# A change to a kernel

A Trainium2 kernel in raw Bass. Each change is traced through the code before it is run; then its result is given, and at the end why.

## The inputs

From the reference program:

~~~python
kernel_name = 'mk_seq_preln_d2_jaxref_r8_522aa0'
~~~

The reference program's inputs, by name, type and shape:

~~~text
L0_attn_encodings: float32 [32, 256, 128]
L0_attn_attn_W: float32 [128, 384]
L0_attn_attn_b: float32 [384]
L0_attn_out_W: float32 [128, 128]
L0_attn_out_b: float32 [128]
L0_ffn_gate: float32 [128, 8]
L0_ffn_W1: float32 [8, 128, 256]
L0_ffn_b1: float32 [8, 256]
L0_ffn_W2: float32 [8, 256, 128]
L0_ffn_b2: float32 [8, 128]
L1_attn_qkv_w: float32 [128, 384]
L1_attn_qkv_b: float32 [384]
L1_attn_out_w: float32 [128, 128]
L1_attn_out_b: float32 [128]
L1_ffn_gate_kernel: float32 [128, 8]
L1_ffn_w0_kernel: float32 [8, 128, 256]
L1_ffn_w1_kernel: float32 [8, 128, 256]
L1_ffn_wo_kernel: float32 [8, 256, 128]
~~~

## The kernel

This version passes the check below. Parts that the changes do not touch are left out, as marked.

~~~python
from contextlib import ExitStack
import concourse.bass as bass
from concourse import mybir
ALU = mybir.AluOpType
ACT = mybir.ActivationFunctionType
AX = mybir.AxisListType
F32 = mybir.dt.float32
F32R = mybir.dt.float32r
BF16 = mybir.dt.bfloat16
U32 = mybir.dt.uint32
I32 = mybir.dt.int32
P = 128
D = 128
SEQ = 256
TILES = SEQ // P
HEADS = 16
HD = D // HEADS
GROUPS = 4
SLOTS = HEADS // GROUPS
EXPERTS = 8
HID = 256
CHUNKS = HID // P
EPS = 1e-5
SCALE = float(HD) ** -0.5
FILL = -10000.0
FLOOR = -FILL / SCALE
NEG = -1e30
RING = 3
VG, VC = 137, 32
VW = GROUPS * VG
ATTN_SLOTS = 12
UNITS = 3 * GROUPS
PICKS = 2
GRANULE = 256
TOKENS = 32 * SEQ
EARLY = 26
GRANULES = 72
GRANULES_A = -((8 * 255 - EARLY * 512) // GRANULE)
GRANULES_B = GRANULES - GRANULES_A
UNROLL = 12
STRIDE = GRANULE + TOKENS
ROW = D + 2
SPILL = EXPERTS * STRIDE
TURN_AT = ({(3, 4): 0, (3, 8): 1, (4, 1): 2, (4, 4): 3, (4, 7): 4, (4, 10): 5, (5, 1): 6, (5, 4): 7, (5, 7): 8, (5, 10): 9,
# ... lines 45 to 47 left out
LAST_STATIC = 17
FILL_AT = 19
STOP = 60
ADD_AT = {69: 0, 70: 1, 72: 2, 74: 3, 75: 4, 76: 5}
EARLY_DONE = (EARLY * 512 + 8 * 255) // GRANULE
RAMP_AT = {(0, 8): 68, (0, 9): 69, (0, 10): 70, (0, 11): 71, (1, 1): 72, (1, 3): 73, (1, 6): 74, (1, 7): 75, (1, 9): 76}
class Batch:
    def __init__(self, least, loop, count, unroll=RING):
        self.exists = least >= 0 and least < count
        self.past = least >= count
        self.least = min(least, count - 1) if loop is None else least
        self.number = self.least if loop is None else loop * unroll + least
        self.ring = self.least % RING
        self.turn = self.least // RING if loop is None else loop * (unroll // RING) + least // RING
        self.pair = self.least % 2
        self.six = self.least % UNROLL
        self.sixth = self.least // UNROLL if loop is None else loop + least // UNROLL
def pipeline(eng, count, deepest, slots, work, also=None, unroll=RING, done=0, static=0, stop=None, until=None, begin=None):
    stop = stop or count
    first = max(deepest, static)
    while (stop - first) % unroll:
        first += 1
    for i in range(done, first):
        for slot in range(slots):
            work(lambda back, i=i: Batch(i - back, None, count, unroll), slot)
            if begin:
                begin(i, slot)
    with eng.Fori(0, (stop - first) // unroll) as loop:
        for u in range(unroll):
            for slot in range(slots):
                work(lambda back, u=u: Batch(first + u - back, loop, count, unroll), slot)
    for i in range(stop, until or count + deepest):
        for slot in range(slots):
            work(lambda back, i=i: Batch(i - back, None, count, unroll), slot)
            if also:
                also(i, slot)
def run(eng, count, blocks, last):
    for layer, (attention, prepare, table, feed_forward) in enumerate(blocks):
        turns = TURN_AT[layer]
        def with_attention(i, slot):
            step = i - count - layer
            if step == 2 and slot >= 9:
                for k in range(3 * (slot - 9), min(3 * (slot - 8), EXPERTS)):
                    prepare(0, k)
            if layer and step == 3 and slot >= 8:
                for k in range(2 * (slot - 8), 2 * (slot - 7)):
                    prepare(1, k)
            table(step, slot)
            if (step, slot) in turns:
                feed_forward(lambda back: Batch(turns[(step, slot)] - back, None, GRANULES, UNROLL), 0)
        def shifted(at, slot):
            attention(at, slot)
        def after_combine(at, slot):
            attention(lambda back: at(back + 1), slot, at(0))
        def with_experts(i, slot):
            if layer and i in ADD_AT:
                last(ADD_AT[i])
        def with_last_experts(i, slot):
            if (i, slot) in RAMP_AT:
                blocks[0][3](lambda back: Batch(RAMP_AT[(i, slot)] - back, None, GRANULES, UNROLL), 0)
        pipeline(eng, count, 8 + layer, ATTN_SLOTS, after_combine if layer else shifted, with_attention, begin=with_last_experts if layer else None)
        pipeline(eng, GRANULES, 8, 1, feed_forward, with_experts, unroll=UNROLL, done=len(turns), static=LAST_STATIC + 1, stop=STOP, until=None if layer else min(RAMP_AT.values()))
    for part in range(len(ADD_AT), count // 4):
        last(part)
def build(nc, w, x_dram, out_dram):
    BATCHES = x_dram.shape[0]
    with ExitStack() as ctx:
        def sb(name, shape, dt=F32):
            return ctx.enter_context(nc.sbuf_tensor(name, shape, dt))
        def sem(name):
            return ctx.enter_context(nc.semaphore(name))
        X = sb("X", [P, BATCHES * TILES, D])
        kz = sb("kz", [P, RING, HEADS, SEQ], F32R)
        q_stack = sb("q_stack", [P, RING, GROUPS, SEQ], F32R)
        halves = sb("halves", [P, RING, 4, SEQ], F32R)
        probs = sb("probs", [P, GROUPS, SLOTS, 3 * P])
        v_pad = sb("v_pad", [P, RING, TILES, VW])
        xn = sb("xn", [P, TILES, D])
# ... lines 126 to 138 left out
        c_fill = sb("c_fill", [P, RING, TILES, HEADS])
        c_u = sb("c_u", [P, RING, TILES * SLOTS, GROUPS, HD + 1])
        o_rows = sb("o_rows", [P, 2, SEQ])
        o_sum = sb("o_sum", [P, TILES * SLOTS, GROUPS, HD + 1])
        o_rden = sb("o_rden", [P, TILES * SLOTS * GROUPS])
        o_norm = sb("o_norm", [P, TILES, D])
        o_t = sb("o_t", [P, SEQ])
# ... lines 146 to 191 left out
        q_flat = q_stack[:, :, :, :].rearrange("p a b c -> p (a b c)")
        k_flat = halves[:, :, :, :].rearrange("p a b c -> p (a b c)")
        s_flat = up_part[:, :, :].rearrange("p e h -> p (e h)")
        z_flat = kz[:, :, :, :].rearrange("p a b c -> p (a b c)")
        p_flat = probs[:, :, :, :].rearrange("p a b c -> p (a b c)")
        d_flat = w_down[:, :, :, :].rearrange("p e c d -> p (e c d)")
        b_up_flat = b_up[:, :, :].rearrange("p e c -> p (e c)")
        def region(at, *shape):
            n = 1
            for a in shape:
                n *= a
            names = "abc"[:len(shape)]
            return p_flat[:, at:at + n].rearrange("p (" + " ".join(names) + ") -> p " + " ".join(names), **{k: a for k, a in zip(names, shape)})
# ... lines 205 to 213 left out
        def space(flat, at, *shape):
            n = 1
            for a in shape:
                n *= a
            return flat[:, at:at + n] if len(shape) == 1 else flat[:, at:at + n].rearrange("p (a b) -> p a b", a=shape[0])
        rows_dram = nc.dram_tensor("rows_dram", [SPILL + GRANULE, ROW], F32, kind="Internal").ap()
        back_dram = nc.dram_tensor("back_dram", [PICKS * TOKENS, D], F32, kind="Internal").ap()
        back_view = [back_dram[s * TOKENS:(s + 1) * TOKENS, :].rearrange("(p n) d -> p n d", p=P) for s in range(PICKS)]
        def turned_hi(b):
            return halves[:, RING - 1, b.pair, :]
        def turned_lo(b):
            return halves[:, RING - 1, 2 + b.pair, :]
        def up_flat(k, part):
            return (q_flat[:, SEQ * GROUPS:], s_flat)[part]
        def wide_ups(b, k):
            first, second = BW[b.pair]
            return ps[:, first:second + 1, k * HID:(k + 1) * HID]
        def both_ups(part):
            return z_flat[:, part * 2 * EXPERTS * HID:(part + 1) * 2 * EXPERTS * HID]
        def up_w(layer, k, part, e):
            if layer:
                return both_ups(part)[:, (2 * e + k) * HID:(2 * e + k + 1) * HID]
            return up_flat(k, part)[:, e * HID:(e + 1) * HID]
        def up_raw(k, e):
            return (raw_b if k else raw_up)[:, e, :]
        ps = ctx.enter_context(nc.psum_tensor("ps", [P, 8, 512], F32))
        BS, BT, BO, BA, BR = (0, 1, 6), (2, 3), 4, 5, 7
        BU, BH, BX, BY = ((2, 3), (4, 1)), 0, 6, (1, 7)
        BW, BHS = ((2, 3), (0, 1)), (BH, 4)
        LG, PO = slice(SEQ, SEQ + 16), slice(496, 512)
        names = """ln_mv rstd_ok xn_ok t_ps xt_hi_ok xt_lo_ok qk_ps qk_hi_ok qk_lo_ok
            v_ps v_ok s_ps s_max m_ok mt_ps m_rep st_ps p_exp p_sel pv_ok o_rows_ok ot_ps o_norm_ok
            t2_ps o_t_ok y_ps x_ok u_ps c_ok cu_ok os_ok b_ok st_ok ag_ok nm_ok rd_ok""".split()
        S = {n: sem("a_" + n) for n in names + ["r_ok"]}
        rnames = """shift_ok xn_ok t_ps rt_ok lg_ps lg_ok top_ok pick_ok pick_f_ok hot_ok taken_ok next_ok
            odds_ok sum_ok id_ok g_ok tail_ok pos_ps place_ok row_ok""".split()
        R = {n: sem("r_" + n) for n in rnames}
        fnames = "t_ps xh_ok xl_ok up_ps silu_ok h_ok ht_ps ht_ok y_ps raw_ok y_ok".split()
        F = {n: sem("f_" + n) for n in fnames}
        rows_sent = [sem(f"rows_sent{r}") for r in range(RING)]
        written = [sem(f"written{r}") for r in range(RING)]
        xs_in = [sem(f"xs_in{r}") for r in range(UNROLL)]
        y_in, combined, filled, b_in = sem("y_in"), sem("combined"), sem("filled"), sem("b_in")
        count_ps, table_ok, tab, spare_ok, lanes_ok = sem("count_ps"), sem("table_ok"), sem("tab"), sem("spare_ok"), sem("lanes_ok")
        taken_zero, starts_ok, spare_zero = sem("taken_zero"), sem("starts_ok"), sem("spare_zero")
        last_in = [sem(f"last_in{r}") for r in range(4)]
        last_a, last_ok, y_first = sem("last_a"), sem("last_ok"), sem("y_first")
        stacks_in = [sem(f"stacks_in{r}") for r in range(RING)]
        x_first, x_rest = sem("x_first"), sem("x_rest")
        w_attn = [sem("w_attn0"), sem("w_attn1")]
        w_raw_in = [sem("w_raw_in0"), sem("w_raw_in1")]
        w_gate_in, w_ffn_in, w_split = sem("w_gate_in"), sem("w_ffn_in"), sem("w_split")
        up_in, up2_in, up_hi, up_split = sem("up_in"), sem("up2_in"), sem("up_hi"), sem("up_split")
        masks_ok, consts_dve, kz_ok = sem("masks_ok"), sem("consts_dve"), sem("kz_ok")
        kz_zero, causal_ok, no_floor = sem("kz_zero"), sem("causal_ok"), sem("no_floor")
        b_v_wide, b_v_ps, b_out_ok = sem("b_v_wide"), sem("b_v_ps"), sem("b_out_ok")
        dve_chain, pool_chain = sem("dve_chain"), sem("pool_chain")
        pool_passed, dve_passed, sp_passed = sem("pool_passed"), sem("dve_passed"), sem("sp_passed")
        stored = sem("stored")
        block = ctx.enter_context(nc.Block())
        def after(eng, s, b, per, count, base):
            if b.exists:
                eng.wait_ge(s, b.number * per + (base * per + count))
            elif b.past:
                eng.wait_ge(s, b.number * per + (base * per + per))
        STACK_DMAS = 3 * SLOTS + 3
        def stacks_done(eng, b, layer):
            if b.exists:
                eng.wait_ge(stacks_in[b.ring], (b.turn + (layer * TURNS[b.ring] + 1)) * (16 * STACK_DMAS))
        def after_norms(eng, s, first, second, layer):
            done = layer * (BATCHES + LAG) + 1
            if first.exists:
                eng.wait_ge(s, first.number + done)
            elif second.exists:
                eng.wait_ge(s, second.number + LAG + done)
            else:
                eng.wait_ge(s, first.number + done)
        def tiles(b):
            return X[:, bass.ds(b.number * TILES, TILES), :]
        def one_tile(b, t):
            return X[:, b.number * TILES + t, :]
        def v_view(r, kt, n):
            return v_pad[:, r, kt, :].rearrange("p (g x) -> p g x", g=GROUPS)[:, :, 0:SLOTS * VC]\
                .rearrange("p g (c y) -> p g c y", c=SLOTS)[:, :, :, 0:n]
        TURNS = [(BATCHES - r + RING - 1) // RING for r in range(RING)]
        FIRST = 4
        X_PARTS = ((4, 8), (8, 16), (16, 24), (24, BATCHES))
        TAB = (20, 20)
        LAG = 5
        def turns_before(b, layer):
            return b.turn + layer * TURNS[b.ring]
        def xs_turn(b, layer):
            return b.sixth + layer * ((GRANULES - b.six + UNROLL - 1) // UNROLL)
        def granule_turn(b, layer):
            return b.turn + layer * (GRANULES // RING)
        x_view = x_dram.rearrange("b (t p) d -> p (b t) d", p=P)
        out_view = out_dram.rearrange("b (t p) d -> p (b t) d", p=P)
        @block.sync
        def _(sp):
            sp.dma_start(X[:, 0:FIRST * TILES, :], x_view[:, 0:FIRST * TILES, :]).then_inc(x_first, 16)
            for layer in range(2):
                sp.dma_start(w_raw[:, layer, :, :], w["qkv_w"][layer]).then_inc(w_raw_in[layer], 16)
                sp.dma_start(b_qk[:, layer, :], w["qk_b"][layer]).then_inc(w_attn[layer], 16)
                sp.dma_start(b_v[:, layer:layer + 1], w["v_b"][layer]).then_inc(w_attn[layer], 16)
                sp.dma_start(w_out[:, layer, :], w["out_w"][layer]).then_inc(w_attn[layer], 16)
                sp.dma_start(b_out[:, layer, :], w["out_b"][layer].partition_broadcast(P)).then_inc(w_attn[layer], 16)
            for layer in range(2):
                sp.dma_start(gate_raw[:, layer, :], w["gate"][layer]).then_inc(w_gate_in, 16)
            sp.dma_start(b_up[:, :, :], w["b1"]).then_inc(w_gate_in, 16)
            def load_up(dst, up, signal):
                sp.dma_start(dst[:, :, :], up.rearrange("e d h -> d e h")).then_inc(signal, 16)
            def load_down(layer):
                sp.dma_start(w_down[:, :, :, :], w["down"][layer].rearrange("e (c p) d -> p e c d", p=P)).then_inc(w_ffn_in, 16)
            def load_later(step):
                if step < len(X_PARTS):
                    part = slice(X_PARTS[step][0] * TILES, X_PARTS[step][1] * TILES)
                    sp.dma_start(X[:, part, :], x_view[:, part, :]).then_inc(x_rest, 16)
                if step == len(X_PARTS):
                    sp.wait_ge(w_split, 2)
                    load_up(raw_up, w["up"][0][0], up_in)
                    load_down(0)
            def early_rows_written(layer):
                for r in range(RING):
                    sp.wait_ge(written[r], 32 * ((GRANULES // RING) * layer + (EARLY_DONE - r + RING - 1) // RING))
            def sp_queries(b, part):
                sp.dma_start(q_stack[32 * part:32 * part + 32, b.ring, :, :].bitcast(F32), halves[:, b.ring, 2 * (part == 1), :].bitcast(F32))\
                  .then_inc(stacks_in[b.ring], 16)
            for layer in range(2):
                base = layer * BATCHES
                def step(at, slot):
                    b = at(0)
                    if layer and b.exists:
                        if b.least == 0:
                            early_rows_written(0)
                        if b.least == RING:
                            sp.wait_ge(F["raw_ok"], GRANULES)
                            load_up(raw_up, w["up"][1][0], up_in)
                            sp.wait_ge(F["y_ps"], GRANULES)
                            load_down(1)
                            for r in range(RING):
                                sp.wait_ge(written[r], 32 * (GRANULES // RING))
                        after(sp, combined, at(1), 1, 1, 0)
                        sp.sem_inc(sp_passed)
                        if b.least == 0:
                            sp.wait_ge(table_ok, 1)
                        for s in range(PICKS):
                            sp.dma_start(y_back[:, s, :, :], back_view[s][:, bass.ds(b.number * TILES, TILES), :]).then_inc(y_in, 16)
                    b = at(layer)
                    at_ring = at(RING + layer)
                    if b.exists:
                        after(sp, S["qk_hi_ok"], b, 1, 1, base)
                        after(sp, S["st_ps"], at_ring, UNITS, UNITS, base)
                        if layer == 0 and b.least < RING:
                            sp.wait_ge(kz_zero, b.least + 1)
                        if layer and b.least == 1:
                            sp.wait_ge(F["up_ps"], GRANULES)
                        for part in (0, 1, 2):
                            if part == 2:
                                sp_queries(b, 0)
                                sp_queries(b, 2)
                                after(sp, S["qk_lo_ok"], b, 1, 1, base)
                                sp_queries(b, 1)
                            for c in range(SLOTS):
                                row = 32 * part + HD * c
                                dst = kz[row:row + HD, b.ring, :, :].rearrange("p (g c) t -> p g c t", c=SLOTS)[:, :, c, :]
                                sp.dma_start(dst.bitcast(F32), halves[32 * c:32 * c + 32, b.ring, 1 + 2 * (part == 2), :].bitcast(F32))\
                                  .then_inc(stacks_in[b.ring], 16)
                        if layer == 0 and b.least <= len(X_PARTS):
                            load_later(b.least)
                pipeline(sp, BATCHES, 4 + layer, 1, step)
                sp.wait_ge(S["pv_ok"], BATCHES * GROUPS * (layer + 1))
                if layer:
                    sp.dma_start(raw_b, w["up"][1][1].rearrange("e d h -> d e h")).then_inc(up2_in, 16)
                sp.wait_ge(table_ok, 2 * layer + 1)
                for r in range(RING):
                    sp.wait_ge(rows_sent[r], 64 * (TURNS[r] * layer + (EARLY - r + RING - 1) // RING))
                def granule(at, slot):
                    b = at(0)
                    if b.exists:
                        back = at(UNROLL)
                        if layer == 0 and b.least == 4:
                            sp.wait_ge(up_split, EXPERTS)
                            sp.dma_start(b_down, w["b2"].rearrange("e d -> (e d)").partition_broadcast(P)).then_inc(b_in, 16)
                        if b.least == FILL_AT + 4:
                            for r in range(RING):
                                sp.wait_ge(rows_sent[r], 64 * TURNS[r] * (layer + 1))
                            sp.wait_ge(filled, 16 * (1 + EXPERTS * (layer + 1)))
                            sp.wait_ge(table_ok, 2 * layer + 2)
                        if back.exists:
                            sp.wait_ge(written[back.ring], (granule_turn(back, layer) + 1) * 32)
                            sp.sem_inc(sp_passed)
                            after(sp, F["t_ps"], back, 1, 1, layer * GRANULES)
                            sp.sem_inc(sp_passed)
                        base_row = sp.value_load(tables[0:1, 0, bass.ds(b.number, 1)], min_val=0, max_val=SPILL)
                        sp.dma_start(xs[:, b.six, :, :], rows_dram[bass.ds(base_row, GRANULE), :].rearrange("(p t) c -> p t c", t=TILES)).then_inc(xs_in[b.six], 16)
                        if b.least in range(FILL_AT, FILL_AT + 4):
                            if b.least == FILL_AT:
                                sp.wait_ge(spare_ok, layer + 1)
                                if layer == 0:
                                    sp.dma_start(rows_dram[SPILL:SPILL + GRANULE, :].rearrange("(p t) c -> p t c", t=TILES), spare[:, :, :]).then_inc(filled, 16)
                                sp.wait_ge(starts_ok, layer + 1)
                            for k in (2 * (b.least - FILL_AT), 2 * (b.least - FILL_AT) + 1):
                                at_row = sp.value_load(starts[0:1, k:k + 1], min_val=0, max_val=SPILL)
                                sp.dma_start(rows_dram[bass.ds(at_row, GRANULE), :].rearrange("(p t) c -> p t c", t=TILES), spare[:, :, :]).then_inc(filled, 16)
                pipeline(sp, GRANULES, UNROLL, 1, granule, unroll=UNROLL, static=LAST_STATIC + 1)
            def load_results(i):
                for s in range(PICKS):
                    sp.dma_start(back4[i % 4][:, s, :, :], back_view[s][:, i * 4 * TILES:(i + 1) * 4 * TILES, :]).then_inc(last_in[i % 4], 16)
            def store_rows(i):
                sp.wait_ge(last_ok, i + 1)
                sp.dma_start(out_view[:, i * 4 * TILES:(i + 1) * 4 * TILES, :], X[:, i * 4 * TILES:(i + 1) * 4 * TILES, :]).then_inc(stored, 16)
# ... lines 425 to 439 left out
        def _(pool):
            done = [0]
            def link(ins):
                done[0] += 1
                ins.then_inc(pool_chain, 1)
                pool.wait_ge(pool_chain, done[0])
            nc.gpsimd.memset(kz[0:96, 0, :, :].bitcast(F32), 0.0).then_inc(kz_zero, 1)
            nc.gpsimd.memset(minus_half[:, :, :], -0.5)
            link(nc.gpsimd.memset(ident[:, :], 0.0))
# ... lines 449 to 481 left out
            def parts(layer):
                base = layer * BATCHES
                def rstd_of(b, late):
                    after_norms(pool, S["ln_mv"], b, late, layer)
                    nc.gpsimd.tensor_tensor(rstd[:, :, :], var_eps[:, :, :], minus_half[:, :, :], ALU.pow).then_inc(S["r_ok"], 1)
                    if b.exists:
                        after_norms(pool, S["r_ok"], b, late, layer)
                        pool.sem_inc(pool_passed)
                        for t in range(TILES):
                            ins = nc.gpsimd.tensor_scalar(x_shift[:, t:t + 1], mv[:, 0, t, 0:1], -1.0, rstd[:, 0, t:t + 1], ALU.mult, ALU.mult)
                        ins.then_inc(S["rstd_ok"], 1)
                    if late.exists:
                        if not b.exists:
                            after_norms(pool, S["r_ok"], b, late, layer)
                            pool.sem_inc(pool_passed)
                        for t in range(TILES):
                            ins = nc.gpsimd.tensor_scalar(row_shift[:, t:t + 1], mv[:, 1, t, 0:1], -1.0, rstd[:, 1, t:t + 1], ALU.mult, ALU.mult)
                        ins.then_inc(R["shift_ok"], 1)
                def row_ids(b):
                    after(pool, R["xn_ok"], b, 1, 1, base)
                    pool.sem_inc(pool_passed)
                    number = x_row[:, b.ring, :, :, D + 1].bitcast(I32)
                    if b.least == 0:
                        ins = nc.gpsimd.iota(number, pattern=[[TOKENS, PICKS], [1, TILES]], base=0, channel_multiplier=TILES * BATCHES)
                    else:
                        ins = nc.gpsimd.tensor_scalar(number, x_row[:, (b.ring + RING - 1) % RING, :, :, D + 1].bitcast(I32), TILES, None, ALU.add)
                    ins.then_inc(R["id_ok"], 1)
                def send_row(b, k):
                    if k == 0:
                        after(pool, R["row_ok"], b, 1, 1, base)
                        after(pool, R["tail_ok"], b, 1, 1, base)
                        after(pool, R["id_ok"], b, 1, 1, base)
                        pool.sem_inc(pool_passed)
                    s, t = k // TILES, k % TILES
                    nc.gpsimd.indirect_dma_start(out=rows_dram, out_offset=bass.IndirectOffsetOnAxis(ap=row_at[:, b.ring, s, t:t + 1], axis=0),
                                                 in_=x_row[:, b.ring, s, t, :], in_offset=None).then_inc(rows_sent[b.ring], 16)
                def select_unit(b, g, kind):
                    after(pool, S["p_exp"], b, UNITS, 3 * g + kind + 1, base)
                    pool.sem_inc(pool_passed)
                    view = probs[:, g, :, (kind - 1) * SEQ:(kind - 1) * SEQ + P]
                    nc.gpsimd.affine_select(out=view, in_=view, compare_op=ALU.is_ge, fill=0.0, base=0,
                                            pattern=[[0, SLOTS], [1, P]], channel_multiplier=-1).then_inc(S["p_sel"], 1)
                def attention(at, slot, ahead=None):
                    b0, b2, b3, b4, b5, b6, b7 = at(0), at(2), at(3), at(4), at(5), at(6), at(7)
# ... lines 526 to 534 left out
                    if slot == 7 and ahead and ahead.exists:
                        for s in range(PICKS):
                            if s == 0:
                                after(pool, y_in, ahead, 32, 32, 0)
                            else:
                                after(pool, y_first, ahead, 1, 1, 0)
                            pool.sem_inc(pool_passed)
                            nc.gpsimd.tensor_tensor(tiles(ahead), tiles(ahead), y_back[:, s, :, :], ALU.add).then_inc((y_first, combined)[s], 1)
                    if slot == 2 and b4.exists and layer == 0:
                        after(pool, S["rd_ok"], b4, 1, 1, base)
                        nc.gpsimd.tensor_tensor(o_norm[:, :, :].rearrange("p t (h r) -> p (t h) r", r=HD), o_sum[:, :, :, :].rearrange("p a g r -> p (a g) r")[:, :, 0:HD],
                                                o_rden[:, :].unsqueeze(2).broadcast_to([P, TILES * HEADS, HD]), ALU.mult).then_inc(S["o_norm_ok"], 1)
                    if slot == 2 and b0.exists:
                        after(pool, S["xn_ok"], b0, 1, 1, base)
                        if b0.least == 0 and layer == 0:
                            pool.wait_ge(b_out_ok, 2)
                        pool.sem_inc(pool_passed)
                        nc.gpsimd.tensor_tensor(tiles(b0), tiles(b0), b_out[:, layer, :].unsqueeze(1).broadcast_to([P, TILES, D]),
                                                ALU.add).then_inc(S["b_ok"], 1)
                        if layer == 0 and b0.least < RING - 1:
                            nc.gpsimd.memset(kz[0:96, b0.least + 1, :, :].bitcast(F32), 0.0).then_inc(kz_zero, 1)
                def feed_forward(at, slot):
                    b = at(5)
                    if b.exists:
                        after(pool, F["y_ok"], b, 1, 1, layer * GRANULES)
                        pool.sem_inc(pool_passed)
                        for t in range(TILES):
                            nc.gpsimd.indirect_dma_start(out=back_dram, out_offset=bass.IndirectOffsetOnAxis(ap=xs[:, b.six, t, D + 1:D + 2].bitcast(U32), axis=0),
                                                         in_=y_row[:, b.ring, t, :], in_offset=None,
                                                         bounds_check=PICKS * TOKENS - 1, oob_is_err=False).then_inc(written[b.ring], 16)
                def table(step, slot):
                    if step == 6 and slot == 2:
                        pool.wait_ge(rows_sent[RING - 1], 64 * TURNS[RING - 1] * (layer + 1))
                        nc.gpsimd.memset(spare[:, :, :], 0.0).then_inc(spare_zero, 1)
                        pool.wait_ge(spare_zero, layer + 1)
                        nc.gpsimd.memset(spare[:, :, D + 1:D + 2], 1.0).then_inc(spare_ok, 1)
# ... lines 571 to 573 left out
        def _(act):
            act.wait_ge(consts_dve, 1)
            act.wait_ge(masks_ok, 2)
            def key_ones(r):
                nc.scalar.activation(kz[96:P, r, :, :], one_rows[96:P, :].unsqueeze(2).broadcast_to([32, HEADS, SEQ]), ACT.Copy).then_inc(kz_ok, 1)
            key_ones(0)
            def norm_t_hi(b, base):
                after(act, S["t_ps"], b, 1, 1, base)
                nc.scalar.activation(xt_hi[:, b.ring, :], ps[:, BA, 0:SEQ], ACT.Copy).then_inc(S["xt_hi_ok"], 1)
            def parts(layer):
                base = layer * BATCHES
                def attention(at, slot, ahead=None):
                    b0, b1, b2, b3, b4, b5, b6 = (at(i) for i in range(7))
                    b, u = (b2, slot - 9) if slot >= 9 else (b3, slot + 3)
                    if b.exists:
                        g, kind = u // 3, u % 3
                        if layer and b.least == 0 and u == 0:
                            for r in range(RING):
                                act.wait_ge(written[r], 32 * (GRANULES // RING))
                        after(act, S["st_ps"], b, UNITS, u + 1, base)
                        p = at(3) if slot >= 9 else at(4)
                        if kind == 0:
                            after(act, S["pv_ok"], p, GROUPS, g + 1, base)
                        dst = (probs[:, g, 0:2, 0:SEQ], probs[:, g, 2:4, 0:SEQ], probs[:, g, :, SEQ:3 * P])[kind]
                        nc.scalar.activation(dst, ps[:, BT[u % 2], :].rearrange("p (c q) -> p c q", q=SEQ if kind < 2 else P), ACT.Exp, scale=SCALE)\
                          .then_inc(S["p_exp"], 1)
                    if slot == 1 and b0.exists:
                        after(act, S["rstd_ok"], b0, 1, 1, base)
                        after(act, S["t_ps"], b1, 1, 1, base)
                        for t in range(TILES):
                            ins = nc.scalar.activation(xn[:, t, :], X[:, b0.number * TILES + t, :], ACT.Identity, bias=x_shift[:, t:t + 1], scale=rstd[:, 0, t:t + 1])
                        ins.then_inc(S["xn_ok"], 1)
                    if slot == 0 and b4.exists:
                        after(act, S["pv_ok"], b4, GROUPS, GROUPS, base)
                        after(act, S["ot_ps"], at(5), 1, 1, base)
                        nc.scalar.activation(o_rows[:, :, :].rearrange("p a t -> p (a t)"), ps[:, BO, :], ACT.Copy)\
                          .then_inc(S["o_rows_ok"], 1)
                    if slot == 1 and b1.exists:
                        after(act, S["v_ps"], b1, 1, 1, base)
                        after(act, S["pv_ok"], b4, GROUPS, GROUPS, base)
                        for t in range(TILES):
                            ins = nc.scalar.activation(v_view(b1.ring, t, HD), ps[:, BA, t * P:(t + 1) * P].rearrange("p (g c r) -> p g c r", g=GROUPS, c=SLOTS), ACT.Copy)
                        ins.then_inc(S["v_ok"], 1)
                    if slot == 5 and b4.exists:
                        after(act, S["t2_ps"], b4, 1, 1, base)
                        nc.scalar.activation(o_t[:, :], ps[:, BR, 0:SEQ], ACT.Copy).then_inc(S["o_t_ok"], 1)
                    if slot == 3 and b0.exists:
                        norm_t_hi(b0, base)
                    if slot == 4 and b5.exists:
                        after(act, R["shift_ok"], b5, 1, 1, base)
                        past = at(5 + RING)
                        if past.exists:
                            act.wait_ge(rows_sent[past.ring], (turns_before(past, layer) + 1) * 64)
                        elif layer and b5.least < RING:
                            act.wait_ge(rows_sent[b5.ring], TURNS[b5.ring] * 64)
                        if layer and b5.least == RING - 1:
                            act.wait_ge(filled, 16 * (1 + EXPERTS))
                        for t in range(TILES):
                            ins = nc.scalar.activation(x_row[:, b5.ring, :, t, 0:D], one_tile(b5, t).unsqueeze(1).broadcast_to([P, PICKS, D]), ACT.Identity, bias=row_shift[:, t:t + 1], scale=rstd[:, 1, t:t + 1])
                        ins.then_inc(R["xn_ok"], 1)
                    if slot == 5 and b0.exists:
                        if b0.least == 0:
                            act.wait_ge(w_attn[layer], 64)
                        after(act, S["qk_ps"], b0, 1, 1, base)
                        stacks_done(act, at(RING), layer)
                        for t in range(2):
                            ins = nc.scalar.activation(halves[:, b0.ring, t, :], ps[:, BA, t * SEQ:(t + 1) * SEQ], ACT.Identity, bias=b_qk[:, layer, t:t + 1])
                        ins.then_inc(S["qk_hi_ok"], 1)
                        if layer == 0 and b0.least < RING - 1:
                            key_ones(b0.least + 1)
                    if slot == 7 and b2.exists:
                        after(act, S["mt_ps"], b2, 1, 1, base)
                        after(act, S["s_ps"], b2, UNITS, UNITS, base)
                        nc.scalar.activation(q_stack[96:P, b2.ring, :, :], ps[96:P, BA, 0:SEQ].unsqueeze(1).broadcast_to([32, GROUPS, SEQ]), ACT.Copy)\
                          .then_inc(S["m_rep"], 1)
                        if layer == 0:
                            after(act, S["cu_ok"], at(2 + RING), 1, 1, base)
                            nc.scalar.activation(c_fill[:, b2.ring, :, :], neg_m[:, b2.ring, :, :, 0], ACT.Exp, bias=fill_bias[:, :], scale=SCALE)\
                              .then_inc(S["c_ok"], 1)
                    if slot == 10 and b5.exists:
                        after(act, R["t_ps"], b5, 1, 1, base)
                        after(act, R["lg_ps"], b6, 1, 1, base)
                        nc.scalar.activation(rt[:, :], ps[:, BR, 0:SEQ], ACT.Copy).then_inc(R["rt_ok"], 1)
                    if slot == 4 and b6.exists:
                        after(act, R["top_ok"], b6, 1, 1, base)
                        after(act, R["tail_ok"], at(7), 1, 1, base)
                        for t in range(TILES):
                            ins = nc.scalar.activation(odds[:, t, 0:1], top[:, t, 0:1], ACT.Exp, scale=-1.0, bias=top[:, t, 1:2])
                        ins.then_inc(R["odds_ok"], 1)
                fbase = layer * GRANULES
                def feed_forward(at, slot):
                    b1, b2, b3, b4, b5 = (at(i) for i in range(1, 6))
                    if b1.exists:
                        after(act, F["t_ps"], b1, 1, 1, fbase)
                        after(act, F["up_ps"], at(3), 1, 1, fbase)
                        if b1.least == 0:
                            act.wait_ge(stacks_in[RING - 1], 16 * STACK_DMAS * TURNS[RING - 1] * (layer + 1))
                        nc.scalar.activation(turned_hi(b1), ps[:, BX, 0:SEQ], ACT.Copy).then_inc(F["xh_ok"], 1)
                    if b5.exists:
                        after(act, *((F["y_ps"] if layer else F["raw_ok"]), b5, 1, 1, 0 if layer == 0 else fbase))
                        past = at(8)
                        if past.exists:
                            act.wait_ge(written[past.ring], (granule_turn(past, layer) + 1) * 32)
                        elif layer and b5.least < RING:
                            act.wait_ge(written[b5.ring], 32 * (GRANULES // RING))
                        for t in range(TILES):
                            ins = nc.scalar.activation(y_row[:, b5.ring, t, :], ps[:, BY[layer], t * D:(t + 1) * D], ACT.Copy, scale=xs[:, b5.six, t, D:D + 1])
                        ins.then_inc(F["y_ok"], 1)
                    if layer and b2.exists:
                        after(act, F["up_ps"], b2, 1, 1, fbase)
# ... lines 684 to 698 left out
                def prepare(k, e):
                    if e == 0 and k == 0:
                        act.wait_ge(S["st_ps"], BATCHES * UNITS * (layer + 1))
                        act.wait_ge(up_in, 16 * (layer + 1))
                    if e == 0 and k == 1:
                        act.wait_ge(up2_in, 16)
                    nc.scalar.activation(up_w(layer, k, 0, e), up_raw(k, e), ACT.Copy).then_inc(up_hi, 1)
# ... lines 706 to 708 left out
        def _(pe):
# ... lines 710 to 714 left out
            def parts(layer):
                base = layer * BATCHES
                def turn_norm(b):
                    after(pe, S["xn_ok"], b, 1, 1, base)
                    if b.least == 0 and layer == 0:
                        pe.wait_ge(masks_ok, 1)
                    for t in range(TILES):
                        ins = nc.tensor.transpose(ps[:, BA, t * P:(t + 1) * P], xn[:, t, :], ident[:, :])
                    ins.then_inc(S["t_ps"], 1)
                def attention(at, slot, ahead=None):
                    b0, b1, b2, b3, b4, b5, b6, b7 = (at(i) for i in range(8))
                    b, u = (b1, slot - 6) if slot >= 6 else (b2, slot + 6)
                    if b.exists:
# ... lines 728 to 733 left out
                        if u >= 3:
                            after(pe, S["s_max"], b, UNITS, u - 2, base)
                        else:
                            after(pe, S["s_max"], at(2), UNITS, UNITS - 2 + u, base)
                        bank = ps[:, BS[u % 3], :]
                        if kind != 1:
                            if u == 0 and b.least == 0 and layer == 0:
                                pe.wait_ge(causal_ok, 1)
                            nc.tensor.matmul(bank.rearrange("p (c k) -> p c k", c=SLOTS), ident_b[:, :], mask_b[:, :].unsqueeze(1).broadcast_to([P, SLOTS, P]),
                                             start=True, stop=False, skip_group_check=True)
                        nc.tensor.matmul(bank, q_stack[0:96, b.ring, g, qt * P:(qt + 1) * P], kz[0:96, b.ring, g * SLOTS:(g + 1) * SLOTS, kt * P:(kt + 1) * P],
                                         start=(kind == 1), stop=True, skip_group_check=True).then_inc(S["s_ps"], 1)
                    if slot == 8 and b2.exists:
# ... lines 747 to 754 left out
                    if b.exists:
# ... lines 756 to 760 left out
                        if u >= 2:
                            after(pe, S["p_exp"], b, UNITS, u - 1, base)
                        else:
                            after(pe, S["p_exp"], at(3), UNITS, UNITS - 1 + u, base)
                        heads, kt = (range(2), range(2, 4), range(4))[kind], kind // 2
                        for j, c in enumerate(heads):
                            n = SEQ - kt * P
                            ins = nc.tensor.matmul(ps[:, BT[u % 2], j * n:(j + 1) * n], kz[:, b.ring, g * SLOTS + c, kt * P:(kt + 1) * P],
                                                   q_stack[:, b.ring, g, kt * P:], start=True, stop=True, skip_group_check=True)
                        ins.then_inc(S["st_ps"], 1)
                    if slot in (2, 5, 8, 11) and b3.exists:
                        g = (slot - 2) // 3
# ... lines 773 to 777 left out
                        for kt in range(TILES):
                            for c in range(SLOTS):
                                lo = g * P + c * VC if g < 3 else 3 * VG + c * VC
                                ins = nc.tensor.matmul(ps[32 * c:32 * c + 32, BO, col + kt * P:col + SEQ], v_pad[:, b3.ring, kt, lo:lo + 32],
# ... lines 782 to 828 left out
                    if slot == 0 and b3.exists and layer == 0:
# ... lines 830 to 835 left out
                        for t, kt, m, first in ((0, 0, 0, True), (0, 1, 1, False), (1, 1, 0, True)):
                            vv = v_view(b3.ring, kt, HD + 1)
                            ins = nc.tensor.matmul(ps[:, BA, t * 144:(t + 1) * 144], later[:, m, :], vv, start=first, stop=(kt == 1), skip_group_check=True)
                        ins.then_inc(S["u_ps"], 1)
# ... lines 840 to 872 left out
                def feed_forward(at, slot):
# ... lines 874 to 876 left out
                    if b2.exists:
                        if b2.least == 0:
                            pe.wait_ge(table_ok, 2 * layer + 1)
                            pe.wait_ge(S["p_exp"], after_all * UNITS)
                            pe.wait_ge(S["o_rows_ok"], after_all)
                            pe.wait_ge(up_split, EXPERTS * (1 + 2 * layer))
# ... lines 883 to 893 left out
                    if b3.exists:
                        after(pe, F["h_ok"], b3, 1, 1, fbase)
                        after(pe, F["ht_ok"], b4, 1, 1, fbase)
                        if b3.least == 0:
                            pe.wait_ge(S["s_max"], after_all * UNITS)
                        for ch in range(CHUNKS):
                            for t in range(TILES):
# ... lines 901 to 915 left out
                    if b0.exists:
                        pe.wait_ge(xs_in[b0.six], (xs_turn(b0, layer) + 1) * 16)
                        if b0.least == 0:
                            pe.wait_ge(S["s_max"], after_all * UNITS)
                        after(pe, F["xl_ok"], b1, 1, 1, fbase)
                        for t in range(TILES):
# ... lines 922 to 926 left out
        def _(dve):
# ... lines 928 to 937 left out
            for r in range(RING):
                for g in range(GROUPS):
                    at = g * VG + HD
                    ins = nc.vector.memset(v_pad[:, r, :, at:at + 3 * VC + 1:VC], 1.0)
            ins.then_inc(consts_dve, 1)
            chain = [1]
            def link(ins):
                chain[0] += 1
                ins.then_inc(dve_chain, 1)
                dve.wait_ge(dve_chain, chain[0])
            def weights(layer):
                dve.wait_ge(w_attn[layer], 64)
                nc.vector.tensor_copy(o_norm[:, layer, :], b_v[:, layer:layer + 1].broadcast_to([P, D])).then_inc(b_v_wide, 1)
                dve.wait_ge(w_raw_in[layer], 16)
                link(nc.vector.tensor_copy(w_hi[:, layer, :, :], w_raw[:, layer, :, :]))
                nc.vector.tensor_tensor(w_lo[:, layer, :, :], w_raw[:, layer, :, :], w_hi[:, layer, :, :].bitcast(F32), ALU.subtract).then_inc(w_split, 1)
            def output_bias():
                dve.wait_ge(b_v_ps, 2)
                for layer in range(2):
                    nc.vector.tensor_tensor(b_out[:, layer, :], b_out[:, layer, :], ps[:, BR, layer * D:(layer + 1) * D], ALU.add).then_inc(b_out_ok, 1)
            def parts(layer):
                base = layer * BATCHES
                def stats_of(b, late):
                    if late.exists:
                        after(dve, S["x_ok"], late, 1, 1, base)
                        dve.sem_inc(dve_passed)
                    if b.exists and layer:
                        after(dve, combined, b, 1, 1, 0)
                        dve.sem_inc(dve_passed)
                    two = [(k, one) for k, one in enumerate((b, late)) if one.exists]
                    for k, one in reversed(two):
# ... lines 969 to 971 left out
                    after_norms(dve, S["st_ok"], b, late, layer)
                    dve.sem_inc(dve_passed)
                    for k, one in two:
                        for t in range(TILES):
# ... lines 976 to 979 left out
                def norm_t_lo(b):
                    after(dve, S["xt_hi_ok"], b, 1, 1, base)
                    nc.vector.tensor_tensor(xt_lo[:, b.ring, :], ps[:, BA, 0:SEQ], xt_hi[:, b.ring, :].bitcast(F32), ALU.subtract).then_inc(S["xt_lo_ok"], 1)
                def choose(b, past):
                    if layer == 0 and b.least == 0:
                        dve.wait_ge(lanes_ok, 3)
                    after(dve, R["lg_ok"], b, 1, 1, base)
                    dve.sem_inc(dve_passed)
                    after(dve, R["odds_ok"], past, 1, 1, base)
                    dve.sem_inc(dve_passed)
                    for t in range(TILES):
                        ins = nc.vector.max(top[:, t, :], lg[:, t, :])
                    ins.then_inc(R["top_ok"], 1)
                    after(dve, R["top_ok"], b, 1, 1, base)
                    dve.sem_inc(dve_passed)
                    for t in range(TILES):
                        ins = nc.vector.max_index(pick[:, t, :], top[:, t, :], lg[:, t, :])
# ... lines 997 to 1008 left out
                def rows_of(b):
                    after(dve, R["pos_ps"], b, 1, 1, base)
                    nc.vector.tensor_tensor(place[:, :, :, :], hot[:, :, :, :], ps[:, BA, PO].rearrange("p (t e) -> p t e", t=TILES).unsqueeze(1).broadcast_to([P, PICKS, TILES, EXPERTS]),
                                            ALU.mult).then_inc(R["place_ok"], 1)
                    after(dve, R["place_ok"], b, 1, 1, base)
                    with nc.allow_low_precision(reason="row numbers under 2 ** 17 are exact"):
                        nc.vector.tensor_reduce(row_at[:, b.ring, :, :], place[:, :, :, :], AX.X, ALU.add).then_inc(R["row_ok"], 1)
                def attention(at, slot, ahead=None):
# ... lines 1017 to 1020 left out
                    def maximum(pieces):
                        if b.exists and not sent[0]:
                            after(dve, S["s_ps"], b, UNITS, u + 1, base)
                            nc.vector.tensor_reduce(neg_max[:, b.ring, (0, 1, 1)[kind], (0, 0, 1)[kind], g * SLOTS:(g + 1) * SLOTS], ps[:, BS[u % 3], :].rearrange("p (c k) -> p c k", c=SLOTS),
                                                    AX.X, ALU.max, negate=True).then_inc(S["s_max"], 1)
                        sent[0] = 1
# ... lines 1027 to 1041 left out
                    if slot == 1 and b3.exists and layer == 0:
                        after(dve, S["u_ps"], b3, 1, 1, base)
                        after(dve, S["c_ok"], b3, 1, 1, base)
                        for t in range(TILES):
                            out = c_u[:, b3.ring, t * SLOTS:(t + 1) * SLOTS, :, :]
                            ins = nc.vector.tensor_tensor(out, ps[:, BA, t * 144:(t + 1) * 144].rearrange("p (g c r) -> p c g r", g=GROUPS, c=SLOTS),
                                                          c_fill[:, b3.ring, t, :].rearrange("p (g c) -> p c g", g=GROUPS).unsqueeze(3).broadcast_to([P, SLOTS, GROUPS, HD + 1]), ALU.mult)
# ... lines 1049 to 1074 left out
                    if slot == 2 and b4.exists:
# ... lines 1076 to 1079 left out
                        if layer == 0:
# ... lines 1081 to 1083 left out
                            after(dve, S["os_ok"], b4, 1, 1, base)
                            nc.vector.reciprocal(rden, o_sum[:, :, :, HD]).then_inc(S["rd_ok"], 1)
                        else:
                            for gg, src in sums:
# ... lines 1088 to 1127 left out
                def prepare(k, e):
                    dve.wait_ge(up_hi, EXPERTS * (layer + k) + e + 1)
                    nc.vector.tensor_tensor(up_w(layer, k, 1, e), up_raw(k, e), up_w(layer, k, 0, e).bitcast(F32), ALU.subtract).then_inc(up_split, 1)
                def table(step, slot):
                    if step == 1 and slot >= 6:
                        table_early(slot - 5)
                    if step == 2 and slot <= 10:
                        for k in range(min(2 * slot, slot + 3), min(2 * slot + 2, slot + 4)):
                            table_early(k + 7)
                    if step == 6:
                        for k in range(min(2 * slot, slot + 8), min(2 * slot + 2, slot + 9)):
                            table_rest(k + 1)
# ... lines 1140 to 1183 left out
                def table_rest(k):
                    V = 2 * EXPERTS
# ... lines 1186 to 1263 left out
            def last(i):
                part = X[:, i * 4 * TILES:(i + 1) * 4 * TILES, :]
                dve.wait_ge(last_in[i % 4], 32 * (i // 4 + 1))
                nc.vector.tensor_tensor(part, part, back4[i % 4][:, 0, :, :], ALU.add).then_inc(last_a, 1)
                dve.wait_ge(last_a, i + 1)
                nc.vector.tensor_tensor(part, part, back4[i % 4][:, 1, :, :], ALU.add).then_inc(last_ok, 1)
            run(dve, BATCHES, [parts(0), parts(1)], last)
def kernel(**inputs):
# ... lines 1272 to 1276 left out
    def dram(name, a):
        a = _np.ascontiguousarray(a)
        arrays[name] = a
        return nc.dram_tensor(name, a.shape, mybir.dt.from_np(a.dtype), kind="ExternalInput").ap()
    i = {k: _np.asarray(v) for k, v in inputs.items()}
    w0, w1 = i["L0_attn_attn_W"], i["L1_attn_qkv_w"]
    b0, b1 = i["L0_attn_attn_b"], i["L1_attn_qkv_b"]
    def columns(a):
        return _np.concatenate([a[:, 0:2].transpose(0, 1, 2, 4, 3).reshape(len(a), 2, D), a[:, 2:3].transpose(0, 1, 3, 2, 4).reshape(len(a), 1, D)], 1)
# ... lines 1286 to 1300 left out
    out = nc.dram_tensor("out", x.shape, F32, kind="ExternalOutput").ap()
# ... lines 1302 to 1305 left out
~~~

## The check

Each version is built for the chip and then run in the instruction-level simulator with its race detector on. The run must end, and the outputs must be finite and agree with the reference within bounds. A version can fail by a data race, a semaphore race, a deadlock, NaN or inf, wrong values, a read of memory that it has not written, or a refusal by the build. The simulator fills memory that was never written with NaN and refuses most reads of bytes that still belong to an earlier tile.

## Change 1, to the kernel above

~~~diff
--- before.py
+++ after.py
@@ -268,7 +268,7 @@
         kz_zero, causal_ok, no_floor = sem("kz_zero"), sem("causal_ok"), sem("no_floor")
         b_v_wide, b_v_ps, b_out_ok = sem("b_v_wide"), sem("b_v_ps"), sem("b_out_ok")
         dve_chain, pool_chain = sem("dve_chain"), sem("pool_chain")
-        pool_passed, dve_passed, sp_passed = sem("pool_passed"), sem("dve_passed"), sem("sp_passed")
+        pool_passed, dve_passed, sp_passed, act_passed = sem("pool_passed"), sem("dve_passed"), sem("sp_passed"), sem("act_passed")
         stored = sem("stored")
         block = ctx.enter_context(nc.Block())
         def after(eng, s, b, per, count, base):
@@ -288,6 +288,10 @@
                 eng.wait_ge(s, second.number + LAG + done)
             else:
                 eng.wait_ge(s, first.number + done)
+        def send_keys(eng, b, part, c):
+            row = 32 * part + HD * c
+            dst = kz[row:row + HD, b.ring, :, :].rearrange("p (g c) t -> p g c t", c=SLOTS)[:, :, c, :]
+            eng.dma_start(dst.bitcast(F32), halves[32 * c:32 * c + 32, b.ring, 1 + 2 * (part == 2), :].bitcast(F32)).then_inc(stacks_in[b.ring], 16)
         def tiles(b):
             return X[:, bass.ds(b.number * TILES, TILES), :]
         def one_tile(b, t):
@@ -373,11 +377,9 @@
                                 sp_queries(b, 2)
                                 after(sp, S["qk_lo_ok"], b, 1, 1, base)
                                 sp_queries(b, 1)
-                            for c in range(SLOTS):
-                                row = 32 * part + HD * c
-                                dst = kz[row:row + HD, b.ring, :, :].rearrange("p (g c) t -> p g c t", c=SLOTS)[:, :, c, :]
-                                sp.dma_start(dst.bitcast(F32), halves[32 * c:32 * c + 32, b.ring, 1 + 2 * (part == 2), :].bitcast(F32))\
-                                  .then_inc(stacks_in[b.ring], 16)
+                            if part == 2:
+                                for c in range(SLOTS):
+                                    send_keys(sp, b, part, c)
                         if layer == 0 and b.least <= len(X_PARTS):
                             load_later(b.least)
                 pipeline(sp, BATCHES, 4 + layer, 1, step)
@@ -639,6 +641,14 @@
                         for t in range(2):
                             ins = nc.scalar.activation(halves[:, b0.ring, t, :], ps[:, BA, t * SEQ:(t + 1) * SEQ], ACT.Identity, bias=b_qk[:, layer, t:t + 1])
                         ins.then_inc(S["qk_hi_ok"], 1)
+                        after(act, S["qk_hi_ok"], b0, 1, 1, base)
+                        after(act, S["st_ps"], at(RING), UNITS, UNITS, base)
+                        act.sem_inc(act_passed)
+                        if layer == 0 and b0.least < RING:
+                            act.wait_ge(kz_zero, b0.least + 1)
+                        for part in range(2):
+                            for c in range(SLOTS):
+                                send_keys(act, b0, part, c)
                         if layer == 0 and b0.least < RING - 1:
                             key_ones(b0.least + 1)
                     if slot == 7 and b2.exists:
~~~

### Trace

1. The hunks, in order.
 - A semaphore `act_passed` is added.
 - A helper `send_keys(eng, b, part, c)` is added. It copies `halves[32c:32c+32, b.ring, 1 or 3, :]` into 8 rows of `kz[..., b.ring, ...]` and adds 16 to `stacks_in[b.ring]`.
 - On SP, the key copies of parts 0 and 1 are removed; part 2 and the three query copies stay, as do SP's waits.
 - On ACT, slot 5 of `attention`, after the two activations that write `halves`, there are new waits on `qk_hi_ok`, `st_ps` of `at(RING)` and `kz_zero`, then 8 copies, ahead of `key_ones`.

2. `act_passed`: it is only incremented, once per batch per layer, by ACT. No printed line waits on it, so it holds nothing back.

3. Do the copies still add up? `STACK_DMAS = 3 * SLOTS + 3` is 15. SP now sends 3 queries and 4 part-2 keys, which is 7; ACT sends 2 * 4 = 8. The sum is 15, and a turn still adds 240. Rows are the same: part 0 gives 0..31, part 1 gives 32..63, part 2 gives 64..95. The helper uses `kz`, `halves`, `SLOTS`, `HD`, `F32` and `stacks_in`, all bound before the engine programs run.

4. Can increments from two queues meet a wait too early? `stacks_done` waits for a multiple of 240 per ring slot. The Trainium skill's DMA page warns that two DMAs sharing one semaphore can satisfy a partial count; here a wait for 240 needs all 15 full increments. The next turn's copies on that slot cannot start before `stacks_done(act, at(RING), layer)`, which ACT passes before writing `halves`; SP's copies follow `qk_hi_ok` of the same batch. Turns do not mix, and this closes.

5. Is the source written before ACT's copies read it? Parts 0 and 1 read half index 1, which the second activation (t = 1) writes. The increment of `qk_hi_ok` sits on that activation, and `after(act, S["qk_hi_ok"], b0, 1, 1, base)` waits for it. ACT may issue a DMA: the DMA page lists ACT as an HWDGE issuer, and both sides are viewed as F32, so no cast is involved.

6. `kz_zero`, for batches 0, 1, 2 in layer 0: ACT waits for 1, 2, 3. Pool gives 1 at its start, 2 at slot 2 of batch 0 and 3 at slot 2 of batch 1. Those need `xn_ok`, which ACT raises at slot 1 of the same batch, before slot 5. No cycle shows there.

7. Now the wait `after(act, S["st_ps"], at(RING), UNITS, UNITS, base)`. Steps 0, 1 and 2 have no `at(3)` (least is negative, neither `exists` nor `past`), so nothing is waited for. At step 3, layer 0, b0 = 3 and `at(3)` is batch 0. The wait is `0 * 12 + (0 + 12)`, so `st_ps >= 12`: every transposed score unit of batch 0 must be done.

8. What has ACT released by then? Its exponent work per slot is `b, u = (b2, slot - 9) if slot >= 9 else (b3, slot + 3)`. For batch 0:
 - step 2, slots 9, 10, 11: u = 0, 1, 2;
 - step 3, slots 0 to 5: u = 3, 4, 5, 6, 7, 8.
 The slot-5 exponent (u = 8) stands ahead of the `if slot == 5 and b0.exists` block. So `p_exp` is at most 9 when ACT reaches the new wait. Unit u = 9 belongs to slot 6, after it in ACT's program.

9. What does PE need for `st_ps` to reach 12? Each unit increments it once. Before a unit PE runs, for `u >= 2`, `after(pe, S["p_exp"], b, UNITS, u - 1, base)`. For batch 0:
 - u = 9 waits for `p_exp >= 8`, available;
 - u = 10 waits for `p_exp >= 9`, available once slot 5's exponent completes, so `st_ps` can reach 11;
 - u = 11 waits for `p_exp >= 10`.
 The tenth increment is ACT's u = 9, at slot 6 of step 3. The unit parity agrees: u = 11 and u = 9 share bank `BT[1]`, so PE must not write before that exponent has read it.

10. Could the omitted lines choosing PE's slot for these units change this? They decide where in PE's program the unit stands, not the printed wait `u - 1`. A twelfth increment for batch 0 comes only from its unit 11, behind `p_exp >= 10`. No other printed line increments `st_ps` or `p_exp`. Running PE earlier does not help.

11. Does ACT's wait really hold its later exponent? `eng.wait_ge` is in ACT's own stream, and the PSUM page of the Trainium skill calls the ScalarE queue strict FIFO. ACT stands at `st_ps >= 12` with u = 9 unissued; PE stands at `p_exp >= 10` with `st_ps` at 11. Each waits for the other, without any timing choice.

12. Why was the same count harmless on SP? SP has `after(sp, S["st_ps"], at_ring, UNITS, UNITS, base)`, but SP does no exponent work, so ACT could go on to slot 6 while SP was held. The move puts the wait in front of the work that satisfies it. Middle trips in the loop would repeat the shape, with `at(3)` of number n and the same missing tenth increment; the run never gets to them or to the last trip.

13. Anything earlier? In steps 0 to 2 the `kz` slots are written for the first time after `kz_zero`; `key_ones` writes rows 96..127, apart from the copied rows 0..63. Both copies and SP's part 2 write disjoint rows. No race is seen in those steps.

14. Weighing: counts, sources, zeroing and semaphore turns close. The new `st_ps` wait at slot 5 of step 3 forms a certain two-engine cycle between ACT and PE on every schedule, early in layer 0. The forecast is a hang.

Verdict before the run: it deadlocks (chance of passing: 3 in 100).

### Result

The version deadlocked.

~~~text
DeadlockException: Deadlock detected!
simulate(): machine quiescent with 45 timeline(s) still parked — deadlock:
  core 0 I-101: parked on SemWait { wait: SyncWait { sync_type: semaphore, id: 116, ant_name: Some("a_st_ps"), wait_mode: sem_ge_imm, wait_value: Some(12), wait_reg: None }, receive_overhead_ns: 0 }
  core 0 I-20400: parked on SemWait { wait: SyncWait { sync_type: semaphore, id: 111, ant_name: Some("a_s_ps"), wait_mode: sem_ge_imm, wait_value: Some(28), wait_reg: None }, receive_overhead_ns: 7 }
  core 0 I-2216: parked on SemWait { wait: SyncWait { sync_type: semaphore, id: 117, ant_name: Some("a_p_exp"), wait_mode: sem_ge_imm, wait_value: Some(11), wait_reg: None }, receive_overhead_ns: 8 }
  core 0 I-4863: parked on SemWait { wait: SyncWait { sync_type: semaphore, id: 116, ant_name: Some("a_st_ps"), wait_mode: sem_ge_imm, wait_value: Some(12), wait_reg: None }, receive_overhead_ns: 4 }
  core 0 I-9450: parked on SemWait { wait: SyncWait { sync_type: semaphore, id: 117, ant_name: Some("a_p_exp"), wait_mode: sem_ge_imm, wait_value: Some(10), wait_reg: None }, receive_overhead_ns: 29 }
[cut]
~~~

## Trying a fix

Steps 8 to 11 found this fault. The message's `a_st_ps` wait for 12 includes ACT's new slot-5 wait, and its `a_p_exp` wait for 10 is PE's before unit 11. The copies must stand after ACT's own exponents of `at(RING)`, the last at slot 8.

~~~diff
--- before.py
+++ after.py
@@ -642,4 +642,7 @@
                             ins = nc.scalar.activation(halves[:, b0.ring, t, :], ps[:, BA, t * SEQ:(t + 1) * SEQ], ACT.Identity, bias=b_qk[:, layer, t:t + 1])
                         ins.then_inc(S["qk_hi_ok"], 1)
+                        if layer == 0 and b0.least < RING - 1:
+                            key_ones(b0.least + 1)
+                    if slot == 8 and b0.exists:
                         after(act, S["qk_hi_ok"], b0, 1, 1, base)
                         after(act, S["st_ps"], at(RING), UNITS, UNITS, base)
@@ -650,6 +653,4 @@
                             for c in range(SLOTS):
                                 send_keys(act, b0, part, c)
-                        if layer == 0 and b0.least < RING - 1:
-                            key_ones(b0.least + 1)
                     if slot == 7 and b2.exists:
                         after(act, S["mt_ps"], b2, 1, 1, base)
~~~

At slot 8 the exponent for unit 11 of `at(3)` already waits for `st_ps >= 12`, so the copy wait adds no new dependency. PE first scores batch b0 at slot 6 of the next step, after these copies are issued. The 240 count and the `halves` reuse wait are unchanged. The remaining risk is an ordering in left-out PE lines or an alias of `kz` in layer 1, which looks small. Chance of passing: 88 in 100.

The patched version passed the check.

The run confirms that the slot-8 place ends the deadlock with the two-queue key copies kept; the patched version was not run on a chip. "The copies must stand after ACT's own exponents" is too strong: by the printed waits `st_ps` 12 needs `p_exp` 10, reached once slot 6's unit 9 is done. An earlier slot than 8 was not run, and PE's order there is in left-out lines. The patch cures the fault: ACT now issues the exponents of units 9 to 11 of `at(RING)` before it meets the copy wait. Layer 1 shares the lines. That PE waits for the copies rests on left-out lines.

## Why change 1 failed

The rule is in the code: a wait in an engine's own stream must not stand ahead of the work that its count depends on. In the first passing kernel only SP held this wait among the stack copies, and SP issues no exponents. A chip would hang too: the cycle is in the semaphores, and the Trainium skill gives unsatisfiable semaphore waits as a usual cause of hangs. That is not run.

The trace in hindsight. The forecast was right. Steps 7 to 9 decided it, and step 11 closed the cycle; the message prints the needed 10 and 12, not the counts reached. Step 4 is too broad: for layer 1's first three batches `at(RING)` does not exist, so `stacks_done` waits for nothing there; the forecast does not rest on it. Step 10 met left-out PE lines, but it rested on the printed wait `u - 1` and on one increment per unit. The pass of the patched version, which keeps the two-queue copies into `stacks_in` and the `kz_zero` waits, agrees with steps 3, 5 and 6 in the simulator only.

To carry over. When DMA issue and its waits move from SP to a compute engine, count at that exact slot what the engine itself has already issued towards each awaited semaphore, through the other engine's waits as well.
